# A change to a kernel

A Trainium2 kernel in raw Bass. Each change is traced through the code before it is run; then its result is given, and at the end why.

## The inputs

From the reference program:

~~~python
kernel_name = 'mk_seq_preln_d1_jaxref_r8_f879c2'
~~~

The reference program's inputs, by name, type and shape:

~~~text
L0_attn_x: float32 [8, 512, 128]
L0_attn_w_qkv: float32 [384, 128]
L0_attn_w_proj: float32 [128, 128]
L0_attn_q_norm_w: float32 [8]
L0_attn_k_norm_w: float32 [8]
L0_ffn_signatures_raw: float32 [64, 128]
L0_ffn_knot_values: float32 [8]
L0_ffn_temperature: float32 [1]
L0_ffn_compress_w1: float32 [128, 32]
L0_ffn_compress_b1: float32 [32]
L0_ffn_compress_w2: float32 [32, 2]
L0_ffn_compress_b2: float32 [2]
L0_ffn_spline_w1: float32 [64, 2, 16]
L0_ffn_spline_b1: float32 [64, 16]
L0_ffn_spline_w2: float32 [64, 16, 1]
L0_ffn_spline_b2: float32 [64, 1]
L0_ffn_directions: float32 [64, 128]
L0_ffn_norm_gamma: float32 [128]
L0_ffn_norm_beta: float32 [128]
L0_ffn_output_scale: float32 [1]
~~~

## The kernel

This version passes the check below. Parts that the changes do not touch are left out, as marked.

~~~python
from contextlib import ExitStack
import numpy as np
import concourse.bass as bass
from concourse import mybir
F32 = mybir.dt.float32
BF16 = mybir.dt.bfloat16
ALU = mybir.AluOpType
ACT = mybir.ActivationFunctionType
AX = mybir.AxisListType
P = 128
B, T, D = 8, 512, 128
H, HD = 16, 8
TT = T // P
NT = B * TT
NQ = H // 4
# ... lines 16 to 20 left out
SLOTS = 5
SW = 1024
VW = 32
# ... lines 24 to 29 stand in the diff
THETA = 32.0
# ... lines 31 to 34 left out
C_ID = 0
C_MASK = C_ID + P
C_COS = C_MASK + P
C_SIN = C_COS + TT * HD
C_STEP = C_SIN + TT * HD
C_J = C_STEP + KNOTS
C_PREF = C_J + KNOTS
# ... lines 42 to 44 left out
V_KW = V_QW + HD
V_KNOT = V_KW + HD
V_TEMP = V_KNOT + KNOTS
V_B1 = V_TEMP + 1
# ... lines 49 to 61 left out
def build(nc, x_d, wqkv_d, wproj_d, sig_d, cw1_d, tab_d, vec_d, const_d, out_d):
    with ExitStack() as ctx:
        def sb(name, shape, dt=F32):
            return ctx.enter_context(nc.sbuf_tensor(name, shape, dt))
        def psum(name, shape):
            return ctx.enter_context(nc.psum_tensor(name, shape, F32))
        def sem(name):
# ... lines 69 to 76 stand in the diff
        wproj = sb("wproj", [P, D])
        wsc = sb("wsc", [P, NSC])
        sig = sb("sig", [P, NTILE])
        sg = sb("sg", [P, 3, NTILE])
        csum = sb("csum", [P, 2, NCL])
# ... lines 82 to 88 stand in the diff
        xn = sb("xn", [P, TT, D])
        xnT = sb("xnT", [P, T])
        zqk = sb("zqk", [P, TT, 2 * D])
# ... lines 92 to 98 stand in the diff
        stq = sb("stq", [P, NQ, 2, T], BF16)
        stk = sb("stk", [P, NQ, 2, T], BF16)
        vaug = sb("vaug", [P, TT, H, VW])
        pt = sb("pt", [P, 2, SLOTS * SW])
# ... lines 103 to 114 stand in the diff
        wabs = sb("wabs", [P, 4])
# ... lines 116 to 118 left out
        nparts = sb("nparts", [P, TT * 4, NP])
# ... lines 120 to 126 stand in the diff
        mvc = sb("mvc", [P, NT, 2])
        lnrc = sb("lnrc", [P, 6, NT])
        psS = psum("psS", [P, 2, SW])
        psO = psum("psO", [P, 2, 512])
        psA = psum("psA", [P, 512])
        psC = psum("psC", [P, 512])
        scratch = nc.dram_tensor("stacks", [B, 2, H, 6, HD, T], BF16, kind="Internal").ap()
        (const_in, w_in, x0_in, x1_in, xr_in, out_done, scr_done,
         wsc_ready, rope_ready, zeros_ready,
# ... lines 136 to 146 stand in the diff
            "wsc_ready rope_ready zeros_ready "
# ... lines 148 to 181 stand in the diff
        ident = const[:, C_ID:C_ID + P]
        eps_ln = const[:, C_EPS:C_EPS + 1]
# ... lines 184 to 193 stand in the diff
            far = eng.value_load(beyond[0:1, 0:1], min_val=0, max_val=1)
            with eng.If(far > 0):
                main(True)
# ... lines 197 to 203 stand in the diff
        def _(sp):
            sp.dma_start(const[:, :], const_d).then_inc(const_in, 16)
            sp.dma_start(xs[:, 0], x_d[0].rearrange("(t p) d -> p t d", p=P)).then_inc(x0_in, 16)
            sp.dma_start(vec[:, :], vec_d.broadcast_to([P, NVEC])).then_inc(w_in, 16)
            sp.dma_start(wqkv[:, :], wqkv_d).then_inc(w_in, 16)
            sp.dma_start(xs[:, 1], x_d[1].rearrange("(t p) d -> p t d", p=P)).then_inc(x1_in, 16)
# ... lines 210 to 216 stand in the diff
                for qk, rows in enumerate((Q_PARTS, K_PARTS)):
                    sp.wait_ge(parts_done, i * 2 + (qk + 1))
                    for r in range(6):
                        sp.dma_start(scratch[i, qk, :, r], parts[:, qk, rows[r], :]).then_inc(scr_done, 16)
# ... lines 221 to 237 left out
            def body(b):
                k = place(b)
                if k < B - 1:
                    load_stacks(b + 1)
                if k < B - 2:
                    store_parts(b + 2)
# ... lines 244 to 251 left out
        def _(pe):
            def transposes(dst, srcs):
                for t, s in enumerate(srcs):
                    ins = nc.tensor.transpose(dst[:, t * P:(t + 1) * P], s, ident)
                return ins
# ... lines 257 to 263 left out
            def project(i, t):
                if t == 0:
                    pe.wait_ge(xnT_done, i + 1)
                else:
                    pe.wait_ge(z_copied, i * TT + t)
                nc.tensor.matmul(psA[:, 0:3 * D], xnT[:, t * P:(t + 1) * P], wqkv[:, :],
                                 start=True, stop=True).then_inc(z_done, 1)
            def qk_transposed(i, qk):
# ... lines 272 to 277 stand in the diff
                    pe.wait_ge(rest_done, 2 * i + 1)
                transposes(psA, [qkr[:, t, qk, :] for t in range(TT)]).then_inc(kt_done, 1)
            def maxima(b, j):
# ... lines 281 to 284 left out
                for e in range(4 * TT):
# ... lines 286 to 289 left out
                    bank = psS[:, j % 2, (e % 2) * 512:(e % 2) * 512 + 512]
# ... lines 291 to 337 left out
            def quad_transposed(b, j, free, value):
# ... lines 339 to 342 left out
                transposes(psC, [oT[:, j % 2, t * P:(t + 1) * P] for t in range(TT)]).then_inc(ot_done, 1)
            def heads_transposed(i):
                pe.wait_ge(on_done, (i + 1) * NQ)
                transposes(psC, [on[:, t, :] for t in range(TT)]).then_inc(op_done, 1)
# ... lines 347 to 353 stand in the diff
                pe.wait_ge(xf1_ready, i + 1)
                pe.wait_ge(free, value)
                transposes(psC, [xf1[:, t, :] for t in range(TT)]).then_inc(xt_done, 1)
# ... lines 357 to 365 stand in the diff
                    j = s // SLOTS
# ... lines 367 to 375 left out
                        scores(b + 1, jj, s % SLOTS)
# ... lines 377 to 406 stand in the diff
                            quad_transposed(b, 2, sc_copied, b)
# ... lines 408 to 414 stand in the diff
                    project(i, t)
# ... lines 416 to 421 left out
            def main(exact):
                if exact:
                    maxima(0, 0)
                for s in range(SLOTS):
# ... lines 426 to 448 stand in the diff
            def rsqrt_start(out, tmp, in_, scale, eps, log_sem, done_sem, i):
                nc.scalar.activation(tmp, in_, ACT.Ln, bias=eps, scale=scale).then_inc(log_sem, 1)
# ... lines 451 to 461 left out
            def copy_projected(i, t):
# ... lines 463 to 470 stand in the diff
                if s == 0 and later(b * NQ + j, 2):
# ... lines 472 to 477 stand in the diff
                for c in range(4):
# ... lines 479 to 481 left out
            def body(b, exact):
                k = place(b)
                for s in range(NQ * SLOTS):
                    j = s // SLOTS
                    jj = (j + 1) % NQ
                    if exact and s % SLOTS == 0:
                        if j < NQ - 1 and k < B:
                            load_shift(b, jj)
                        elif j == NQ - 1 and k < B - 1:
                            load_shift(b + 1, jj)
                    if j < NQ - 1 and k < B:
                        exponentials(b, jj, s % SLOTS)
# ... lines 494 to 514 stand in the diff
                copy_projected(0, t)
# ... lines 516 to 521 left out
            def main(exact):
                if exact:
                    load_shift(0, 0)
                for s in range(SLOTS):
# ... lines 526 to 548 stand in the diff
                rsqrt_start(lnrc[:, 1, c], lnrc[:, 0, c], mvc[:, c, 1], 1.0, eps_ln, ln3, r03, k)
        @block.vector
        def _(dve):
# ... lines 552 to 558 stand in the diff
                    ins.then_inc(prep_dve, 1)
                    dve.wait_ge(prep_dve, n[0])
# ... lines 561 to 590 left out
                half = HD // 2
                for qk in range(2):
# ... lines 593 to 596 left out
                    ins = ncv.tensor_tensor(swt[:, :, qk, half:HD], sin[:, :, half:HD],
# ... lines 598 to 674 left out
            def split(i, qk):
                dve.wait_ge(kt_done, 2 * i + (qk + 1))
                if qk == 0 and later(i, 1):
                    dve.wait_ge(scr_done, 12 * 16 * i)
                    dve.wait_ge(parts_done, 2 * i)
                ncv.tensor_copy(parts[:, qk, 0, :], psA[:, :]).then_inc(p1_done, 1)
                dve.wait_ge(p1_done, 2 * i + (qk + 1))
                ncv.tensor_tensor(rest[:, qk, :], psA[:, :], parts[:, qk, 0, :], ALU.subtract).then_inc(rest_done, 1)
                dve.wait_ge(rest_done, 2 * i + (qk + 1))
                ncv.tensor_copy(parts[:, qk, 1, :], rest[:, qk, :]).then_inc(p2_done, 1)
            def maxima(b, j):
                n = b * NQ + j
                for e in range(4 * TT):
# ... lines 688 to 691 left out
                    ncv.tensor_reduce(nmax[:, 0, qb * 4 + c:qb * 4 + c + 1],
                                      psS[:, j % 2, (e % 2) * 512:(e % 2) * 512 + (qb + 1) * P],
                                      axis=AX.X, op=ALU.max, negate=True).then_inc(smax_read, 1)
# ... lines 695 to 697 left out
                for r in range(NP):
                    if r < NP - 1:
# ... lines 700 to 702 left out
                        dst = nmax[:, 1, :] if r == 0 else nparts[:, :, 2]
                        ins = ncv.tensor_tensor(dst, nmax[:, r, :], nmax_b[:, r, :], ALU.subtract)
# ... lines 705 to 711 left out
            def copy_quad(b, j):
                n = b * NQ + j
                dve.wait_ge(pv_done, n + 1)
                if later(n, 2):
                    dve.wait_ge(ot_done, n - 1)
                ncv.tensor_copy(oT[:, j % 2, :], psO[:, j % 2, :]).then_inc(o_copied, 1)
            def normalise(b, j):
                n = b * NQ + j
                dve.wait_ge(ot_done, n + 1)
                o = psC[:, :].rearrange("p (t c w) -> p t c w", t=TT, w=VW)
                ncv.reciprocal(rec[:, :, :], o[:, :, :, HD]).then_inc(rec_done, 1)
                dve.wait_ge(rec_done, n + 1)
                if j == 0 and later(b, 1):
                    dve.wait_ge(op_done, b)
                ncv.tensor_tensor(on[:, :, 32 * j:32 * j + 32].rearrange("p t (c d) -> p t c d", d=HD),
                                  o[:, :, :, 0:HD], rec[:, :, :].unsqueeze(3).broadcast_to([P, TT, 4, HD]),
                                  ALU.mult).then_inc(on_done, 1)
# ... lines 729 to 732 left out
            def norm2_stats(i):
                dve.wait_ge(x1_done, i + 1)
                carry()
                stats(xs[:, i], st6b, mvb, stat2, mv2, i)
            def norm2(i):
# ... lines 738 to 743 left out
                for t in range(TT):
                    ins = ncv.tensor_scalar(xf1[:, t, :], xs[:, i, t, :], mvb[:, t, 0:1], lnrb[:, 4, t:t + 1],
                                            ALU.subtract, ALU.mult)
# ... lines 747 to 754 stand in the diff
                    j = s // SLOTS
                    jj = (j + 1) % NQ
                    if exact and s % SLOTS == 0:
                        if j < NQ - 1 and k < B:
# ... lines 759 to 789 stand in the diff
                    if s == 14:
# ... lines 791 to 794 left out
                    if s == 15 and k < B:
                        copy_quad(b, 2)
# ... lines 797 to 811 stand in the diff
            prepare()
# ... lines 813 to 837 left out
            def link(ins):
# ... lines 839 to 877 stand in the diff
            link(ncv.tensor_tensor(comp[:, :, :], comp[:, :, :],
# ... lines 879 to 906 stand in the diff
                    ins = ncv.bn_stats(st6c[:, t, :], xff[:, t, :])
# ... lines 908 to 931 left out
        def _(pool):
            ncg = nc.gpsimd
            one = const[:, C_J + 1:C_J + 2].unsqueeze(1)
# ... lines 935 to 941 left out
            def rotate_sin(i):
# ... lines 943 to 945 left out
                half = HD // 2
                for a, c in ((0, half), (half, 0)):
                    ins = ncg.tensor_tensor(b4[:, :, :, a:a + half], z4[:, :, :, c:c + half],
                                            sw[:, :, :, a:a + half].broadcast_to([P, 2 * TT, H, half]), ALU.mult)
                ins.then_inc(rope_b, 1)
            def split(i, qk):
                n = 2 * i + (qk + 1)
                pool.wait_ge(p2_done, n)
                ncg.tensor_tensor(parts[:, qk, 2, :], rest[:, qk, :], parts[:, qk, 1, :], ALU.subtract)\
                   .then_inc(parts_done, 1)
            def values(b, j):
# ... lines 957 to 967 stand in the diff
            def body(b):
# ... lines 969 to 987 stand in the diff
                rotate_sin(i)
# ... lines 989 to 1021 stand in the diff
# ... lines 1022 to 1067 left out
~~~

## The check

Each version is built for the chip and then run in the instruction-level simulator with its race detector on. The run must end, and the outputs must be finite and agree with the reference within bounds. A version can fail by a data race, a semaphore race, a deadlock, NaN or inf, wrong values, a read of memory that it has not written, or a refusal by the build. The simulator fills memory that was never written with NaN and refuses most reads of bytes that still belong to an earlier tile.

## Change 1, to the kernel above

~~~diff
--- before.py
+++ after.py
@@ -24,6 +24,8 @@
 NTILE, TPC, NCL = 64, 8, 8
 GRID, COMP, KNOTS = 16, 32, 8
 NSC = NCL + NTILE + COMP
+NG = TT * NCL
+LINKS = 23
 TABW = 4 * GRID + 1 + D
 EPS_LN, EPS_RMS = 1e-5, 1e-6
 SCALE = HD ** -0.5
@@ -69,8 +71,8 @@
             return ctx.enter_context(nc.semaphore(name))
         xs = sb("xs", [P, B, TT, D])
         xf = sb("xf", [P, B, TT, D])
-        sc = sb("sc", [P, NT, NSC])
-        vtok = sb("vtok", [P, B, TT, D])
+        sc = sb("sc", [P, TT, NSC])
+        vtok = sb("vtok", [P, 2, TT, D])
         const = sb("const", [P, NCONST])
         vec = sb("vec", [P, NVEC])
         wqkv = sb("wqkv", [P, 3 * D])
@@ -82,7 +84,7 @@
         cwt = sb("cwt", [P, TT, 2, HD])
         swt = sb("swt", [P, TT, 2, HD])
         wsq = sb("wsq", [P, 2, HD])
-        tab = sb("tab", [NTILE, TABW])
+        tab = sb("tab", [P, TABW])
         st6 = sb("st6", [P, TT, 6])
         mv = sb("mv", [P, TT, 2])
         lnr = sb("lnr", [P, 6, TT])
@@ -92,7 +94,6 @@
         sq = sb("sq", [P, TT, 2 * D])
         rr = sb("rr", [P, 6, TT * 2 * H])
         zn = sb("zn", [P, TT, 2 * D])
-        rb = sb("rb", [P, TT, 2 * D])
         qkr = sb("qkr", [P, TT, 2, D])
         parts = sb("parts", [P, 2, NP, T], BF16)
         rest = sb("rest", [P, 2, T])
@@ -103,12 +104,21 @@
         oT = sb("oT", [P, 2, T])
         rec = sb("rec", [P, TT, 4])
         on = sb("on", [P, TT, D])
-        onT = sb("onT", [P, T])
+        turned = sb("turned", [P, T])
         st6b = sb("st6b", [P, TT, 6])
         mvb = sb("mvb", [P, TT, 2])
         lnrb = sb("lnrb", [P, 6, TT])
         xf1 = sb("xf1", [P, TT, D])
-        xfT = sb("xfT", [P, T])
+        got = sb("got", [P, B, TT, TABW])
+        hid = sb("hid", [P, B, TT, COMP])
+        ex, u7, gate, eq, pref, hot_c, sel, hot_t = (
+            sb(n, [P, NG]) for n in "ex u7 gate eq pref hot_c sel hot_t".split())
+        step = sb("step", [P, NG, KNOTS])
+        cell = sb("cell", [P, NG, KNOTS - 1])
+        line = sb("line", [P, NG, KNOTS - 1])
+        best = sb("best", [P, TT])
+        hot = sb("hot", [P, TT, NTILE])
+        hotT = sb("hotT", [P, 2 * P])
         gap = sb("gap", [P, 1])
         ident_b = sb("ident_b", [P, P], BF16)
         mask_b = sb("mask_b", [P, P], BF16)
@@ -120,7 +130,6 @@
         shift = sb("shift", [4 * NP, T], BF16)
         nrt = sb("nrt", [P, 2])
         dk = sb("dk", [P, KNOTS - 1])
-        top = sb("top", [P, NT])
         comp = sb("comp", [P, 2, NT])
         mag = sb("mag", [P, NT])
         st6c = sb("st6c", [P, NT, 6])
@@ -136,11 +145,11 @@
          stat1, mv1, ln1, r01, nw1, xn_ready, t1_done, xnT_done, z_done, z_copied, sq_done,
          ss_done, lnq, rq0, nwq, rq_done, zn_done, rope_a, rope_b, qkr_done,
          kt_done, p1_done, rest_done, p2_done, parts_done,
-         s_ready, exp_done, masks_ready, v_ready, pv_done, o_copied, ot_done, rec_done, on_done,
+         s_ready, exp_done, masks_ready, v_moved, v_ready, pv_done, o_copied, ot_done, rec_done, on_done,
          op_done, onT_done, pr_done, x1_done,
          stat2, mv2, ln2, r02, nw2, xf1_ready, xf_stored, xt_done, xfT_done, sc_done, sc_copied,
          beyond_ready, smax_ready, smax_read, nmax_step, nmax_ready, shift_ps, shift_ready, shift_in,
-         prep_dve, tail_dve, tail_pool, ex_done, u7_ready, line_ready, sel_ready, hot_ready, hot_done,
+         prep_dve, tail_dve, tail_pool, ex_done, gate_step, u7_ready, line_step, line_ready, sel_ready, hot_ready, hot_done,
          hotT_ready, got_done, got_copied, hid_ready, gelu_done, prod_ready, cpre_ready, tanh_done,
          stat3, mv3, ln3, r03, nw3, yn_ready, ygb_ready, out_ready) = [sem(n) for n in (
             "const_in w_in x0_in x1_in xr_in out_done scr_done "
@@ -148,34 +157,23 @@
             "stat1 mv1 ln1 r01 nw1 xn_ready t1_done xnT_done z_done z_copied sq_done "
             "ss_done lnq rq0 nwq rq_done zn_done rope_a rope_b qkr_done "
             "kt_done p1_done rest_done p2_done parts_done "
-            "s_ready exp_done masks_ready v_ready pv_done o_copied ot_done rec_done on_done "
+            "s_ready exp_done masks_ready v_moved v_ready pv_done o_copied ot_done rec_done on_done "
             "op_done onT_done pr_done x1_done "
             "stat2 mv2 ln2 r02 nw2 xf1_ready xf_stored xt_done xfT_done sc_done sc_copied "
             "beyond_ready smax_ready smax_read nmax_step nmax_ready shift_ps shift_ready shift_in "
-            "prep_dve tail_dve tail_pool ex_done u7_ready line_ready sel_ready hot_ready hot_done "
+            "prep_dve tail_dve tail_pool ex_done gate_step u7_ready line_step line_ready sel_ready hot_ready hot_done "
             "hotT_ready got_done got_copied hid_ready gelu_done prod_ready cpre_ready tanh_done "
             "stat3 mv3 ln3 r03 nw3 yn_ready ygb_ready out_ready").split()]
         stack_in = [sem(f"stack_in{j}") for j in range(NQ)]
-        NG = NT * NCL
-        ptf = pt[:, :, :].rearrange("p a n -> p (a n)")
-        got = ptf[:, 0:NT * TABW].rearrange("p (t n) -> p t n", n=TABW)
-        step = ptf[:, 0:NG * KNOTS].rearrange("p (g k) -> p g k", k=KNOTS)
-        cell = ptf[:, 2048:2048 + NG * (KNOTS - 1)].rearrange("p (g k) -> p g k", k=KNOTS - 1)
-        line = ptf[:, 4096:4096 + NG * (KNOTS - 1)].rearrange("p (g k) -> p g k", k=KNOTS - 1)
-        hot = ptf[:, 8192:8192 + NT * NTILE].rearrange("p (t n) -> p t n", n=NTILE)
-        hotT = vtok[:, :, :, :].rearrange("p b t d -> p (b t d)")[0:NTILE, :]
-        zf = zqk[:, :, :].rearrange("p t d -> p (t d)")
-        sf = sq[:, :, :].rearrange("p t d -> p (t d)")
-        ex, u7, gate, eq = (zf[:, n * NG:(n + 1) * NG] for n in range(4))
-        pref, hot_c, sel, hot_t = (sf[:, n * NG:(n + 1) * NG] for n in range(4))
-        hid = zn[:, :, :].rearrange("p t (a n) -> p (t a) n", n=COMP)
-        prod0 = rb[:, :, :].rearrange("p t (a n) -> p (t a) n", n=COMP)
+        hidf = hid[:, :, :, :].rearrange("p b t n -> p (b t) n")
+        gotf = got[:, :, :, :].rearrange("p b t n -> p (b t) n")
+        prod0 = zn[:, :, :].rearrange("p t (a n) -> p (t a) n", n=COMP)
         prod1 = qkr[:, :, :, :].rearrange("p t k (a n) -> p (t k a) n", n=COMP)
         m01 = rest[:, :, :].rearrange("p a (t n) -> p a t n", n=GRID)
         xsf = xs[:, :, :, :].rearrange("p b t d -> p (b t) d")
         xff = xf[:, :, :, :].rearrange("p b t d -> p (b t) d")
         z4 = zn[:, :, :].rearrange("p t (k h d) -> p (t k) h d", k=2, h=H)
-        b4 = rb[:, :, :].rearrange("p t (k h d) -> p (t k) h d", k=2, h=H)
+        b4 = sq[:, :, :].rearrange("p t (k h d) -> p (t k) h d", k=2, h=H)
         q4 = qkr[:, :, :, :].rearrange("p t k (h d) -> p (t k) h d", h=H)
         cw = cwt[:, :, :, :].rearrange("p t k d -> p (t k) d").unsqueeze(2)
         sw = swt[:, :, :, :].rearrange("p t k d -> p (t k) d").unsqueeze(2)
@@ -184,10 +182,11 @@
         eps_rms = const[:, C_EPS + 1:C_EPS + 2]
         block = ctx.enter_context(nc.Block())
         def over_batches(eng, body):
-            body(0)
-            with eng.Fori(1, B - 3) as b:
+            for b in range(2):
                 body(b)
-            for b in range(B - 3, B + 1):
+            with eng.Fori(2, B - 3) as b:
+                body(b)
+            for b in range(B - 3, B + 2):
                 body(b)
         def either(eng, main):
             eng.wait_ge(beyond_ready, 1)
@@ -197,7 +196,7 @@
             with eng.Else():
                 main(False)
         def place(b):
-            return b if isinstance(b, int) else 1
+            return b if isinstance(b, int) else 2
         def later(i, n):
             return i >= n if isinstance(i, int) else True
         @block.sync
@@ -210,7 +209,8 @@
             sp.dma_start(sig[:, :], sig_d).then_inc(w_in, 16)
             sp.dma_start(wproj[:, :], wproj_d).then_inc(w_in, 16)
             sp.dma_start(wsc[:, NCL + NTILE:NSC], cw1_d).then_inc(w_in, 16)
-            sp.dma_start(tab[:, :], tab_d).then_inc(w_in, 16)
+            sp.dma_start(tab[0:NTILE, :], tab_d).then_inc(w_in, 16)
+            sp.dma_start(tab[NTILE:P, :], tab_d).then_inc(w_in, 16)
             for i in range(2, B):
                 sp.dma_start(xs[:, i], x_d[i].rearrange("(t p) d -> p t d", p=P)).then_inc(xr_in, 16)
             def store_parts(i):
@@ -272,6 +272,8 @@
                 if qk == 0:
                     pe.wait_ge(qkr_done, i + 1)
                     pe.wait_ge(z_copied, (i + 1 if later(i, 1) else 2) * TT)
+                    if later(i, 4):
+                        pe.wait_ge(got_copied, 2 * i - 6)
                     if isinstance(i, int) and i == 1:
                         pe.wait_ge(rest_done, 2)
                 else:
@@ -347,7 +349,7 @@
             def output_projection(i):
                 pe.wait_ge(onT_done, i + 1)
                 for t in range(TT):
-                    ins = nc.tensor.matmul(psC[:, t * D:(t + 1) * D], onT[:, t * P:(t + 1) * P], wproj[:, :],
+                    ins = nc.tensor.matmul(psC[:, t * D:(t + 1) * D], turned[:, t * P:(t + 1) * P], wproj[:, :],
                                            start=True, stop=True)
                 ins.then_inc(pr_done, 1)
             def router_transposed(i, free, value):
@@ -357,9 +359,29 @@
             def router_scores(i):
                 pe.wait_ge(xfT_done, i + 1)
                 for t in range(TT):
-                    ins = nc.tensor.matmul(psC[:, t * NSC:(t + 1) * NSC], xfT[:, t * P:(t + 1) * P], wsc[:, :],
+                    ins = nc.tensor.matmul(psC[:, t * NSC:(t + 1) * NSC], turned[:, t * P:(t + 1) * P], wsc[:, :],
                                            start=True, stop=True)
                 ins.then_inc(sc_done, 1)
+            def hot_transposed(i):
+                pe.wait_ge(hot_ready, i + 1)
+                if isinstance(i, int) and i >= B - 4:
+                    pe.wait_ge(rest_done, 2 * B)
+                else:
+                    pe.wait_ge(z_copied, (i + 5) * TT)
+                if later(i, 1):
+                    pe.wait_ge(got_copied, 2 * i)
+                transposes(psA, [hot[:, 2 * u:2 * u + 2, :].rearrange("p t n -> p (t n)") for u in range(2)])\
+                    .then_inc(hot_done, 1)
+            def gather(i, a):
+                if a == 0:
+                    pe.wait_ge(hotT_ready, i + 1)
+                else:
+                    pe.wait_ge(got_copied, 2 * i + 1)
+                half = slice(NTILE * a, NTILE * (a + 1))
+                for u in range(2):
+                    ins = nc.tensor.matmul(psA[:, u * 256:u * 256 + TABW], hotT[half, u * P:(u + 1) * P], tab[half, :],
+                                           start=True, stop=True)
+                ins.then_inc(got_done, 1)
             def body(b, exact):
                 k = place(b)
                 for s in range(NQ * SLOTS):
@@ -377,30 +399,35 @@
                     if s % SLOTS > 0 and k < B:
                         attend(b, j, (0, 2, 1, 3)[s % SLOTS - 1])
                     if k < B - 2:
-                        if s == 0:
+                        if s == 1:
                             norm_transposed(b + 2)
-                        if s in (2, 4, 6, 8):
-                            project(b + 2, s // 2 - 1)
-                        if s == 16:
+                        if s in (3, 5, 7, 9):
+                            project(b + 2, (s - 3) // 2)
+                        if s == 17:
                             qk_transposed(b + 2, 0)
-                        if s == 18:
+                        if s == 19:
                             qk_transposed(b + 2, 1)
-                    if s == 2 and k >= 1:
+                    if k >= 2:
+                        if s == 11:
+                            hot_transposed(b - 2)
+                        if s in (13, 15):
+                            gather(b - 2, (s - 13) // 2)
+                    if s == 2 and 1 <= k <= B:
                         quad_transposed(b - 1, 3, on_done, b * NQ - 1)
-                    if s == 5 and k >= 1:
+                    if s == 5 and 1 <= k <= B:
                         heads_transposed(b - 1)
-                    if s == 7 and k >= 1:
+                    if s == 7 and 1 <= k <= B:
                         output_projection(b - 1)
                     if s == 9 and k < B:
                         quad_transposed(b, 0, x1_done if k >= 1 else None, b)
                     if s == 12 and k < B:
                         quad_transposed(b, 1, on_done, b * NQ + 1)
-                    if s == 14 and k >= 1:
+                    if s == 14 and 1 <= k <= B:
                         if k < B:
                             router_transposed(b - 1, on_done, b * NQ + 2)
                         else:
                             router_transposed(b - 1, x1_done, b)
-                    if s == 16 and k >= 1:
+                    if s == 16 and 1 <= k <= B:
                         router_scores(b - 1)
                     if s == 18 and k < B:
                         if k >= 1:
@@ -408,7 +435,7 @@
                         else:
                             quad_transposed(b, 2, on_done, b * NQ + 2)
             pe.wait_ge(const_in, 16)
-            pe.wait_ge(w_in, 6 * 16)
+            pe.wait_ge(w_in, 7 * 16)
             for i in range(2):
                 norm_transposed(i)
                 for t in range(TT):
@@ -426,23 +453,6 @@
                     scores(0, 0, s)
                 over_batches(pe, lambda b: body(b, exact))
             either(pe, main)
-            pe.wait_ge(hot_ready, 1)
-            for q in range(NT // 4):
-                if q >= 2:
-                    pe.wait_ge(hotT_ready, q - 1)
-                bank = (psA, psC)[q % 2]
-                for t in range(4):
-                    ins = nc.tensor.transpose(bank[0:NTILE, t * P:(t + 1) * P], hot[:, 4 * q + t, :], ident)
-                ins.then_inc(hot_done, 1)
-            for q in range(NT // 2):
-                pe.wait_ge(hotT_ready, q // 2 + 1)
-                if q >= 4:
-                    pe.wait_ge(got_copied, q - 3)
-                for t in range(2):
-                    ins = nc.tensor.matmul(psS[:, (q % 4) // 2, (q % 2) * 512 + t * 256:(q % 2) * 512 + t * 256 + TABW],
-                                           hotT[:, (2 * q + t) * P:(2 * q + t + 1) * P], tab[:, :],
-                                           start=True, stop=True)
-                ins.then_inc(got_done, 1)
         @block.scalar
         def _(act):
             nc.scalar.preload_act_table_set("natural_log_exp_and_others")
@@ -463,8 +473,9 @@
                 act.wait_ge(z_done, i * TT + (t + 1))
                 if t == 0 and later(i, 1):
                     act.wait_ge(zn_done, i)
+                    act.wait_ge(v_moved, i)
                 nc.scalar.activation(zqk[:, t, :], psA[:, 0:2 * D], ACT.Copy)
-                nc.scalar.activation(vtok[:, i, t, :], psA[:, 2 * D:3 * D], ACT.Copy).then_inc(z_copied, 1)
+                nc.scalar.activation(vtok[:, 0, t, :], psA[:, 2 * D:3 * D], ACT.Copy).then_inc(z_copied, 1)
             def exponentials(b, j, s):
                 g = b * (NQ * SLOTS) + (j * SLOTS + s)
                 act.wait_ge(s_ready, g + 1)
@@ -472,6 +483,23 @@
                     act.wait_ge(pv_done, b * NQ + (j - 1))
                 nc.scalar.activation(pt[:, j % 2, s * SW:(s + 1) * SW], psS[:, (j * SLOTS + s) % 2, :],
                                      ACT.Exp).then_inc(exp_done, 1)
+            def gate_exp(i, r):
+                if r == 0:
+                    act.wait_ge(sc_copied, i + 1)
+                    if later(i, 1):
+                        act.wait_ge(u7_ready, 2 * i)
+                    nc.scalar.activation(ex[:, :].rearrange("p (t c) -> p t c", c=NCL), sc[:, :, 0:NCL], ACT.Exp,
+                                         scale=nrt[:, 0:1]).then_inc(ex_done, 1)
+                else:
+                    act.wait_ge(sel_ready, i + 1)
+                    nc.scalar.activation(ex[:, :], sel[:, :], ACT.Exp, scale=nrt[:, 0:1]).then_inc(ex_done, 1)
+            def copy_hot(i):
+                act.wait_ge(hot_done, i + 1)
+                nc.scalar.activation(hotT[:, :], psA[:, 0:2 * P], ACT.Copy).then_inc(hotT_ready, 1)
+            def copy_got(i, a):
+                act.wait_ge(got_done, 2 * i + (a + 1))
+                src = psA[:, :].rearrange("p (t n) -> p t n", t=2)
+                nc.scalar.activation(got[:, i, a:TT:2, :], src[:, :, 0:TABW], ACT.Copy).then_inc(got_copied, 1)
             def load_shift(b, j):
                 n = b * NQ + j
                 act.wait_ge(shift_ready, n + 1)
@@ -494,21 +522,30 @@
                     elif j == NQ - 1 and k < B - 1:
                         exponentials(b + 1, jj, s % SLOTS)
                     if k < B - 2:
-                        if s in (2, 4, 6, 8):
-                            copy_projected(b + 2, s // 2 - 1)
-                        if s == 10:
+                        if s in (3, 5, 7, 9):
+                            copy_projected(b + 2, (s - 3) // 2)
+                        if s == 11:
                             norm_heads(b + 2)
+                    if k >= 2:
+                        if s == 4:
+                            gate_exp(b - 2, 1)
+                        if s == 12:
+                            copy_hot(b - 2)
+                        if s in (13, 15):
+                            copy_got(b - 2, (s - 13) // 2)
                     if k < B - 3 and s == 15:
                         norm1(b + 3)
-                    if k >= 1:
+                    if 1 <= k <= B:
                         if s == 6:
                             act.wait_ge(op_done, b)
-                            nc.scalar.activation(onT[:, :], psC[:, :], ACT.Copy).then_inc(onT_done, 1)
+                            nc.scalar.activation(turned[:, :], psC[:, :], ACT.Copy).then_inc(onT_done, 1)
                         if s == 11:
                             norm2(b - 1)
                         if s == 15:
                             act.wait_ge(xt_done, b)
-                            nc.scalar.activation(xfT[:, :], psC[:, :], ACT.Copy).then_inc(xfT_done, 1)
+                            nc.scalar.activation(turned[:, :], psC[:, :], ACT.Copy).then_inc(xfT_done, 1)
+                        if s == 18:
+                            gate_exp(b - 1, 0)
             act.wait_ge(const_in, 16)
             norm1(0)
             for t in range(TT):
@@ -526,23 +563,10 @@
                     exponentials(0, 0, s)
                 over_batches(act, lambda b: body(b, exact))
             either(act, main)
-            act.wait_ge(sc_copied, B)
-            nc.scalar.activation(ex.rearrange("p (t c) -> p t c", c=NCL), sc[:, :, 0:NCL], ACT.Exp,
-                                 scale=nrt[:, 0:1]).then_inc(ex_done, 1)
-            act.wait_ge(sel_ready, 1)
-            nc.scalar.activation(ex, sel, ACT.Exp, scale=nrt[:, 0:1]).then_inc(ex_done, 1)
-            act.wait_ge(hid_ready, 1)
-            nc.scalar.activation(hid, hid, ACT.Gelu).then_inc(gelu_done, 1)
-            for q in range(NT // 4):
-                act.wait_ge(hot_done, q + 1)
-                nc.scalar.activation(hotT[:, q * 4 * P:(q + 1) * 4 * P], (psA, psC)[q % 2][0:NTILE, :], ACT.Copy)\
-                  .then_inc(hotT_ready, 1)
+            act.wait_ge(hid_ready, B)
+            nc.scalar.activation(hidf, hidf, ACT.Gelu).then_inc(gelu_done, 1)
             act.wait_ge(cpre_ready, 1)
             nc.scalar.activation(comp[:, :, :], comp[:, :, :], ACT.Tanh).then_inc(tanh_done, 1)
-            for q in range(NT // 2):
-                act.wait_ge(got_done, q + 1)
-                src = psS[:, (q % 4) // 2, (q % 2) * 512:(q % 2) * 512 + 512].rearrange("p (t n) -> p t n", t=2)
-                nc.scalar.activation(got[:, 2 * q:2 * q + 2, :], src[:, :, 0:TABW], ACT.Copy).then_inc(got_copied, 1)
             for k in range(NT // G):
                 act.wait_ge(mv3, k + 1)
                 c = slice(k * G, (k + 1) * G)
@@ -552,7 +576,7 @@
             ncv = nc.vector
             def prepare():
                 dve.wait_ge(const_in, 16)
-                dve.wait_ge(w_in, 6 * 16)
+                dve.wait_ge(w_in, 7 * 16)
                 n = [0]
                 def link(ins):
                     n[0] += 1
@@ -747,8 +771,56 @@
                 ins.then_inc(xf1_ready, 1)
             def copy_scores(i):
                 dve.wait_ge(sc_done, i + 1)
-                ncv.tensor_copy(sc4[:, i], psC[:, 0:TT * NSC]).then_inc(sc_copied, 1)
-            sc4 = sc[:, :, :].rearrange("p (b t) n -> p b (t n)", b=B)
+                if later(i, 1):
+                    dve.wait_ge(hid_ready, i)
+                    dve.wait_ge(ex_done, 2 * i)
+                ncv.tensor_copy(sc[:, :, :].rearrange("p t n -> p (t n)"), psC[:, 0:TT * NSC]).then_inc(sc_copied, 1)
+            def link(ins, i, n):
+                ins.then_inc(gate_step, 1)
+                dve.wait_ge(gate_step, i * LINKS + n)
+            def gates_start(i, r):
+                n = r * 12
+                dve.wait_ge(ex_done, 2 * i + (r + 1))
+                link(ncv.tensor_scalar(ex[:, :], ex[:, :], 1.0, None, ALU.add), i, n + 1)
+                link(ncv.reciprocal(gate[:, :], ex[:, :]), i, n + 2)
+                ncv.tensor_scalar(u7[:, :], gate[:, :], float(KNOTS - 1), None, ALU.mult).then_inc(u7_ready, 1)
+            def gates_finish(i, r, dst):
+                n = r * 12
+                shape = [P, NG, KNOTS]
+                dve.wait_ge(u7_ready, 2 * i + (r + 1))
+                link(ncv.tensor_tensor(step[:, :, :], u7[:, :].unsqueeze(2).broadcast_to(shape),
+                                       const[:, C_STEP:C_STEP + KNOTS].unsqueeze(1).broadcast_to(shape),
+                                       ALU.is_ge), i, n + 3)
+                link(ncv.tensor_tensor(cell[:, :, :], step[:, :, 0:KNOTS - 1], step[:, :, 1:KNOTS], ALU.subtract),
+                     i, n + 4)
+                dve.wait_ge(line_ready, 2 * i + (r + 1))
+                link(ncv.tensor_tensor(cell[:, :, :], cell[:, :, :], line[:, :, :], ALU.mult), i, n + 5)
+                link(ncv.tensor_reduce(gate[:, :], cell[:, :, :], axis=AX.X, op=ALU.add), i, n + 6)
+                g3, e3, p3, d3 = (a[:, :].rearrange("p (t c) -> p t c", c=NCL) for a in (gate, eq, pref, dst))
+                each = best[:, :].unsqueeze(2).broadcast_to([P, TT, NCL])
+                link(ncv.tensor_reduce(best[:, :], g3, axis=AX.X, op=ALU.max), i, n + 7)
+                link(ncv.tensor_tensor(e3, g3, each, ALU.is_ge), i, n + 8)
+                link(ncv.tensor_tensor(p3, e3, const[:, C_PREF:C_PREF + 8].unsqueeze(1).broadcast_to([P, TT, NCL]),
+                                       ALU.mult), i, n + 9)
+                link(ncv.tensor_reduce(best[:, :], p3, axis=AX.X, op=ALU.max), i, n + 10)
+                link(ncv.tensor_tensor(d3, p3, each, ALU.is_equal), i, n + 11)
+            def choose_cluster(i):
+                gates_finish(i, 0, hot_c)
+                c3 = hot_c[:, :].rearrange("p (t c) -> p t c", c=NCL)
+                s4 = step[:, :, :].rearrange("p (t a) c -> p t a c", t=TT)
+                link(ncv.tensor_tensor(s4, sc[:, :, NCL:NCL + NTILE].rearrange("p t (c a) -> p t a c", c=NCL),
+                                       c3.unsqueeze(2).broadcast_to([P, TT, TPC, NCL]), ALU.mult), i, 12)
+                ncv.tensor_reduce(sel[:, :].rearrange("p (t a) -> p t a", a=TPC), s4, axis=AX.X, op=ALU.add)\
+                   .then_inc(sel_ready, 1)
+            def choose_tile(i):
+                gates_finish(i, 1, hot_t)
+                c3 = hot_c[:, :].rearrange("p (t c) -> p t c", c=NCL)
+                t3 = hot_t[:, :].rearrange("p (t c) -> p t c", c=NCL)
+                if later(i, 1):
+                    dve.wait_ge(hot_done, i)
+                ncv.tensor_tensor(hot[:, :, :].rearrange("p t (c a) -> p t c a", c=NCL),
+                                  c3.unsqueeze(3).broadcast_to([P, TT, NCL, TPC]),
+                                  t3.unsqueeze(2).broadcast_to([P, TT, NCL, TPC]), ALU.mult).then_inc(hot_ready, 1)
             def body(b, exact):
                 k = place(b)
                 for s in range(NQ * SLOTS):
@@ -759,31 +831,38 @@
                             maxima(b, jj)
                         elif j == NQ - 1 and k < B - 1:
                             maxima(b + 1, jj)
-                    if s == 0 and k >= 1:
+                    if s == 0 and 1 <= k <= B:
                         copy_quad(b - 1, 3)
-                    if s == 1 and k < B - 2:
+                    if s == 1 and k >= 2:
+                        choose_cluster(b - 2)
+                    if s == 2 and k < B - 2:
                         copy_norm(b + 2)
-                    if s == 3 and k >= 1:
+                    if s == 3 and 1 <= k <= B:
                         normalise(b - 1, 3)
                     if s == 5:
                         if k < B:
                             copy_quad(b, 0)
                         if k < B - 2:
                             head_sums(b + 2, 0)
-                    if s == 8 and k >= 1:
+                    if s == 6 and k >= 2:
+                        gates_start(b - 2, 1)
+                    if s == 8 and 1 <= k <= B:
                         residual(b - 1)
                     if s == 9:
+                        if 1 <= k <= B:
+                            norm2_stats(b - 1)
+                        if k >= 2:
+                            choose_tile(b - 2)
+                    if s == 10:
+                        if k < B:
+                            normalise(b, 0)
+                            copy_quad(b, 1)
                         if k < B - 2:
                             head_sums(b + 2, 1)
-                        if k >= 1:
-                            norm2_stats(b - 1)
-                    if s == 10 and k < B:
-                        normalise(b, 0)
-                        copy_quad(b, 1)
-                    if s == 11 and k < B - 2:
+                    if s == 12 and k < B - 2:
                         head_norm(b + 2)
                         rotate_cos(b + 2)
-                    if s == 12 and k >= 1:
+                    if s == 12 and 1 <= k <= B:
                         norm2(b - 1)
                     if s == 13 and k < B:
                         normalise(b, 1)
@@ -797,15 +876,17 @@
                     if s == 16 and k < B - 3:
                         norm1(b + 3)
                     if s == 17:
-                        if k >= 1:
+                        if 1 <= k <= B:
                             copy_scores(b - 1)
-                        if k < B - 2:
-                            split(b + 2, 0)
+                    if s == 18 and k < B - 2:
+                        split(b + 2, 0)
                     if s == 19:
+                        if 1 <= k <= B:
+                            gates_start(b - 1, 0)
+                        if k < B:
+                            normalise(b, 2)
                         if k < B - 2:
                             split(b + 2, 1)
-                        if k < B:
-                            normalise(b, 2)
             norm1_stats(0)
             norm1(0)
             copy_norm(0)
@@ -839,39 +920,6 @@
                 n[0] += 1
                 ins.then_inc(tail_dve, 1)
                 dve.wait_ge(tail_dve, n[0])
-            def first_of_largest(src, dst):
-                g3, e3, p3, d3 = (a.rearrange("p (t c) -> p t c", c=NCL) for a in (src, eq, pref, dst))
-                link(ncv.tensor_reduce(top[:, :], g3, axis=AX.X, op=ALU.max))
-                link(ncv.tensor_tensor(e3, g3, top[:, :].unsqueeze(2).broadcast_to([P, NT, NCL]), ALU.is_ge))
-                link(ncv.tensor_tensor(p3, e3, const[:, C_PREF:C_PREF + 8].unsqueeze(1).broadcast_to([P, NT, NCL]),
-                                       ALU.mult))
-                link(ncv.tensor_reduce(top[:, :], p3, axis=AX.X, op=ALU.max))
-                link(ncv.tensor_tensor(d3, p3, top[:, :].unsqueeze(2).broadcast_to([P, NT, NCL]), ALU.is_equal))
-            def calibrate(r):
-                dve.wait_ge(ex_done, r + 1)
-                link(ncv.tensor_scalar(ex, ex, 1.0, None, ALU.add))
-                link(ncv.reciprocal(gate, ex))
-                ncv.tensor_scalar(u7, gate, float(KNOTS - 1), None, ALU.mult).then_inc(u7_ready, 1)
-                dve.wait_ge(u7_ready, r + 1)
-                link(ncv.tensor_tensor(step, u7.unsqueeze(2).broadcast_to([P, NG, KNOTS]),
-                                       const[:, C_STEP:C_STEP + KNOTS].unsqueeze(1).broadcast_to([P, NG, KNOTS]),
-                                       ALU.is_ge))
-                link(ncv.tensor_tensor(cell, step[:, :, 0:KNOTS - 1], step[:, :, 1:KNOTS], ALU.subtract))
-                dve.wait_ge(line_ready, r + 1)
-                link(ncv.tensor_tensor(line, line,
-                                       vec[:, V_KNOT:V_KNOT + KNOTS - 1].unsqueeze(1).broadcast_to([P, NG, KNOTS - 1]),
-                                       ALU.add))
-                link(ncv.tensor_tensor(cell, cell, line, ALU.mult))
-                link(ncv.tensor_reduce(gate, cell, axis=AX.X, op=ALU.add))
-            calibrate(0)
-            first_of_largest(gate, hot_c)
-            s4 = step[:, :, :].rearrange("p (t a) c -> p t a c", t=NT)
-            c3 = hot_c.rearrange("p (t c) -> p t c", c=NCL)
-            t3 = hot_t.rearrange("p (t c) -> p t c", c=NCL)
-            link(ncv.tensor_tensor(s4, sc[:, :, NCL:NCL + NTILE].rearrange("p t (c a) -> p t a c", c=NCL),
-                                   c3.unsqueeze(2).broadcast_to([P, NT, TPC, NCL]), ALU.mult))
-            ncv.tensor_reduce(sel.rearrange("p (t a) -> p t a", a=TPC), s4, axis=AX.X, op=ALU.add)\
-               .then_inc(sel_ready, 1)
             dve.wait_ge(prod_ready, 2)
             ncv.tensor_reduce(comp[:, 0, :], prod0, axis=AX.X, op=ALU.add)
             link(ncv.tensor_reduce(comp[:, 1, :], prod1, axis=AX.X, op=ALU.add))
@@ -879,28 +927,23 @@
                                    vec[:, V_B2:V_B2 + 2].unsqueeze(2).broadcast_to([P, 2, NT]), ALU.add))
             cpre = ncv.tensor_copy(mag[:, :], comp[:, 0, :])
             cpre.then_inc(cpre_ready, 1)
-            calibrate(1)
-            first_of_largest(gate, hot_t)
-            ncv.tensor_tensor(hot[:, :, :].rearrange("p t (c a) -> p t c a", c=NCL),
-                              c3.unsqueeze(3).broadcast_to([P, NT, NCL, TPC]),
-                              t3.unsqueeze(2).broadcast_to([P, NT, NCL, TPC]), ALU.mult).then_inc(hot_ready, 1)
             dve.wait_ge(tanh_done, 1)
-            dve.wait_ge(got_copied, NT // 2)
-            w1 = got[:, :, 0:2 * GRID].rearrange("p t (a n) -> p a t n", a=2)
+            dve.wait_ge(got_copied, 2 * B)
+            w1 = gotf[:, :, 0:2 * GRID].rearrange("p t (a n) -> p a t n", a=2)
             for a in range(2):
                 ins = ncv.tensor_tensor(m01[:, a], w1[:, a], comp[:, a, :].unsqueeze(2).broadcast_to([P, NT, GRID]),
                                         ALU.mult)
             link(ins)
             link(ncv.tensor_tensor(m01[:, 0], m01[:, 0], m01[:, 1], ALU.add))
-            link(ncv.tensor_tensor(m01[:, 0], m01[:, 0], got[:, :, 2 * GRID:3 * GRID], ALU.add))
+            link(ncv.tensor_tensor(m01[:, 0], m01[:, 0], gotf[:, :, 2 * GRID:3 * GRID], ALU.add))
             link(ncv.tensor_scalar(m01[:, 0], m01[:, 0], 0.0, None, ALU.max))
-            link(ncv.tensor_tensor(m01[:, 1], m01[:, 0], got[:, :, 3 * GRID:4 * GRID], ALU.mult))
+            link(ncv.tensor_tensor(m01[:, 1], m01[:, 0], gotf[:, :, 3 * GRID:4 * GRID], ALU.mult))
             link(ncv.tensor_reduce(mag[:, :], m01[:, 1], axis=AX.X, op=ALU.add))
-            link(ncv.tensor_tensor(mag[:, :], mag[:, :], got[:, :, 4 * GRID], ALU.add))
+            link(ncv.tensor_tensor(mag[:, :], mag[:, :], gotf[:, :, 4 * GRID], ALU.add))
             link(ncv.tensor_scalar(mag[:, :], mag[:, :], vec[:, V_OS:V_OS + 1], None, ALU.mult))
             def spline_out(k):
                 c = slice(k * G, (k + 1) * G)
-                direction = got[:, c, 4 * GRID + 1:TABW]
+                direction = gotf[:, c, 4 * GRID + 1:TABW]
                 link(ncv.tensor_tensor(direction, direction, mag[:, c].unsqueeze(2).broadcast_to([P, G, D]), ALU.mult))
                 link(ncv.tensor_tensor(xff[:, c, :], xff[:, c, :], direction, ALU.add))
                 for t in range(k * G, (k + 1) * G):
@@ -957,11 +1000,35 @@
                 if later(b, 1):
                     pool.wait_ge(pv_done, b * NQ + (j - (NQ - 1)))
                 else:
-                    pool.wait_ge(z_copied, TT)
-                v = vtok[:, b, :, 32 * j:32 * j + 32].rearrange("p t (c d) -> p t c d", d=HD)
+                    pool.wait_ge(v_moved, 1)
+                v = vtok[:, 1, :, 32 * j:32 * j + 32].rearrange("p t (c d) -> p t c d", d=HD)
                 ncg.tensor_tensor(vaug[:, :, 4 * j:4 * j + 4, 0:HD], v,
                                   one.unsqueeze(1).broadcast_to([P, TT, 4, HD]), ALU.mult)\
                    .then_inc(v_ready, 1)
+            def move_values(i):
+                pool.wait_ge(z_copied, (i + 1) * TT)
+                if later(i, 1):
+                    pool.wait_ge(v_ready, i * NQ)
+                ncg.tensor_tensor(vtok[:, 1], vtok[:, 0], one.broadcast_to([P, TT, D]), ALU.mult).then_inc(v_moved, 1)
+            def lines(i, r):
+                n = 2 * (2 * i + r)
+                shape = [P, NG, KNOTS - 1]
+                pool.wait_ge(u7_ready, 2 * i + (r + 1))
+                ncg.tensor_tensor(line[:, :, :], u7[:, :].unsqueeze(2).broadcast_to(shape),
+                                  const[:, C_J:C_J + KNOTS - 1].unsqueeze(1).broadcast_to(shape), ALU.subtract)\
+                   .then_inc(line_step, 1)
+                pool.wait_ge(line_step, n + 1)
+                ncg.tensor_tensor(line[:, :, :], line[:, :, :], dk[:, :].unsqueeze(1).broadcast_to(shape), ALU.mult)\
+                   .then_inc(line_step, 1)
+                pool.wait_ge(line_step, n + 2)
+                ncg.tensor_tensor(line[:, :, :], line[:, :, :],
+                                  vec[:, V_KNOT:V_KNOT + KNOTS - 1].unsqueeze(1).broadcast_to(shape), ALU.add)\
+                   .then_inc(line_ready, 1)
+            def hidden(i):
+                pool.wait_ge(sc_copied, i + 1)
+                ncg.tensor_tensor(hid[:, i], sc[:, :, NCL + NTILE:NSC],
+                                  vec[:, V_B1:V_B1 + COMP].unsqueeze(1).broadcast_to([P, TT, COMP]), ALU.add)\
+                   .then_inc(hid_ready, 1)
             def store_xf(i):
                 pool.wait_ge(xf1_ready, i + 1)
                 ncg.tensor_tensor(xf[:, i], xf1[:, :, :], one.broadcast_to([P, TT, D]), ALU.mult).then_inc(xf_stored, 1)
@@ -969,19 +1036,28 @@
                 k = place(b)
                 if 1 <= k < B:
                     values(b, 3)
+                if k >= 2:
+                    lines(b - 2, 0)
                 if k < B - 1:
+                    move_values(b + 1)
                     values(b + 1, 0)
+                if k >= 2:
+                    lines(b - 2, 1)
+                if k < B - 1:
                     values(b + 1, 1)
                 if k < B - 2:
                     rotate_sin(b + 2)
-                if k >= 1:
+                if 1 <= k <= B:
                     store_xf(b - 1)
                 if k < B - 1:
                     values(b + 1, 2)
+                if 1 <= k <= B:
+                    hidden(b - 1)
                 if k < B - 2:
                     split(b + 2, 0)
                     split(b + 2, 1)
             pool.wait_ge(rope_ready, 1)
+            move_values(0)
             for j in range(NQ):
                 values(0, j)
             for i in range(2):
@@ -989,33 +1065,18 @@
                 split(i, 0)
                 split(i, 1)
             over_batches(pool, body)
-            pool.wait_ge(sc_copied, B)
-            ncg.tensor_tensor(hid, sc[:, :, NCL + NTILE:NSC],
-                              vec[:, V_B1:V_B1 + COMP].unsqueeze(1).broadcast_to([P, NT, COMP]), ALU.add)\
-               .then_inc(hid_ready, 1)
-            def lines(r):
-                pool.wait_ge(u7_ready, r + 1)
-                shape = [P, NG, KNOTS - 1]
-                ncg.tensor_tensor(line, u7.unsqueeze(2).broadcast_to(shape),
-                                  const[:, C_J:C_J + KNOTS - 1].unsqueeze(1).broadcast_to(shape), ALU.subtract)\
-                   .then_inc(tail_pool, 1)
-                pool.wait_ge(tail_pool, r + 1)
-                ncg.tensor_tensor(line, line, dk[:, :].unsqueeze(1).broadcast_to(shape), ALU.mult)\
-                   .then_inc(line_ready, 1)
-            lines(0)
             pool.wait_ge(gelu_done, 1)
             for a, prod in enumerate((prod0, prod1)):
                 w2 = vec[:, V_W2 + a * COMP:V_W2 + (a + 1) * COMP]
-                ncg.tensor_tensor(prod, hid, w2.unsqueeze(1).broadcast_to([P, NT, COMP]), ALU.mult)\
+                ncg.tensor_tensor(prod, hidf, w2.unsqueeze(1).broadcast_to([P, NT, COMP]), ALU.mult)\
                    .then_inc(prod_ready, 1)
-            lines(1)
             for k in range(NT // G):
                 c = slice(k * G, (k + 1) * G)
                 pool.wait_ge(yn_ready, k + 1)
                 ncg.tensor_tensor(xff[:, c, :], xff[:, c, :],
                                   vec[:, V_GAM:V_GAM + D].unsqueeze(1).broadcast_to([P, G, D]), ALU.mult)\
                    .then_inc(tail_pool, 1)
-                pool.wait_ge(tail_pool, 3 + k)
+                pool.wait_ge(tail_pool, k + 1)
                 ncg.tensor_tensor(xff[:, c, :], xff[:, c, :],
                                   vec[:, V_BET:V_BET + D].unsqueeze(1).broadcast_to([P, G, D]), ALU.add)\
                    .then_inc(ygb_ready, 1)
~~~

### Trace

1. The hunks in order.
   - Constants: `NG` = TT*NCL = 32, `LINKS` = 23.
   - Buffers: `sc` becomes [P, 4, 104], `vtok` becomes [P, 2, 4, 128], `tab` gets 128 partitions. `rb` goes, with `b4` now on `sq`. `onT` and `xfT` become `turned`. `got`, `hid`, `ex`..`hot_t`, `step`, `cell`, `line`, `best`, `hot` and `hotT` become real tensors. `top` goes.
   - Semaphores: `v_moved`, `gate_step` and `line_step` are added. `sel_ready`, `hot_ready`, `u7_ready` and others become per batch.
   - `over_batches` runs bodies 0, 1, a loop over 2..4, then 5..9. `place` gives 2 for a register.
   - SP loads `tab` twice, so `w_in` reaches 7*16.
   - PE: `hot_transposed` and `gather` on psA, shifted slots, tail gathers removed.
   - ACT: `v_moved` wait, `gate_exp`, `copy_hot`, `copy_got`, shifted slots.
   - DVE: gates inside the body, tail calibration removed.
   - Pool: `move_values`, `lines`, `hidden`, and `values` reading `vtok[:, 1]`.

2. Space. Growth: got 24704, hid 4096, eight small arrays 1024, step 1024, cell and line 1792, hot and hotT 2048, best 16, about 34.7 kB. Removed: sc 11648, vtok 12288, rb 4096, one transposed buffer 2048, top 128, about 30.2 kB. Net growth is about 4.5 kB; the total cannot be formed because some allocations are left out.

3. Do the loop bounds cover every batch? Gates of batch i run in body i+2, so i = 7 needs body 9, and `range(B - 3, B + 2)` ends at 9. The register bodies are 2, 3, 4, where `k >= 2`, `k < B - 3` and `1 <= k <= B` all hold; b+3 reaches 7. Body 9 is kept out of old work by the printed `k <= B` guards. DVE lines 791-794 are left out.

4. psA rotation. In body b PE issues `project(b+2)` at s 3..9, `hot_transposed(b-2)` at 11, gathers at 13 and 15, `qk_transposed` at 17 and 19.
   - Body 2, i = 0: the wait is z_copied >= 20, the count after projecting batch 4; correct.
   - Body 5, i = 3: z_copied >= 32, after batch 7.
   - Body 6, i = 4: rest_done >= 16, after all splits.
   - `qk_transposed(i)` waits `got_copied, 2 * i - 6`: for i = 4 that is 2, both gathers of batch 0. For i = 2, 3 the wait is absent, as no gather has run.
   - `gather(i, 0)` waits hotT_ready, so ACT has finished reading the transposes; `gather(i, 1)` waits got_copied 2i+1. This closes.

5. Gather indices. Transposing `hot[:, 2u:2u+2]` puts token tile 2u on rows 0-63 and 2u+1 on rows 64-127. Half a of `hotT` against half a of `tab` gives tile 2u+a, and `got[:, i, a:TT:2, :]` stores u at a+2u. Two blocks at columns 0 and 256, 193 wide, fit one 512-column bank. The row tiles 0 and 64 are separated by got_copied, as the Trainium skill's PSUM page requires for different row tiles. Both `tab` halves are covered by w_in 112.

6. Gate counters. `gates_start(i,0)` links 1, 2; `choose_cluster` 3..12; `gates_start(i,1)` 13, 14; `choose_tile` 15..23. That is 23, and the order is s19 of body b-1, then s1, s6, s9 of body b. `line_step` gains two per call and waits n+1, n+2 with n = 2(2i+r). Does the later `def link(ins)` shadow the three-argument one? The helpers run during the loop, which comes before the tail; the tail calls only the one-argument form. The line with DVE's loop call is left out.

7. Reuse of gate buffers. `copy_scores(i)` waits hid_ready i and ex_done 2i; the DVE read of `sc` by `choose_cluster(i-1)` is linked before that. `u7` is rewritten only after line_ready is awaited in `gates_finish`. `sel` is rewritten after ex_done 2i+2. `hot` waits hot_done i. `line` is rewritten only after a new u7_ready, behind link n+5. All close.

8. `turned`. ACT's write at s 15 follows `norm2`, whose chain goes through x1_done and the residual that consumes pr_done; part of that is left out. The next s 6 write follows `gate_exp(b-1, 0)`, which waits sc_copied, behind the router matmuls. Nothing printed contradicts it. `b4` on `sq` rests on head_sums lines left out.

9. `vtok`. ACT writes half 0: `copy_projected(i)` waits v_moved i, so `move_values(i-1)` has read it. Half 1 is overwritten by `move_values(i)`, which waits `v_ready, i * NQ`, so the four `values(i-1, j)` have read it. Write-after-read closes in both halves.

10. What orders the read after the write of half 1? Pool issues `move_values(b + 1)` and then immediately `values(b + 1, 0)`. The first ends with `.then_inc(v_moved, 1)`. The second, in full, waits in the `later(b, 1)` branch only for `pv_done, b * NQ + (j - (NQ - 1))`; only the `else` branch waits `v_moved, 1`.
   - Batch 0: the prologue runs `move_values(0)`, then `values(0, j)` with v_moved >= 1. Ordered.
   - Body 0: `move_values(1)`, then `values(1, 0)` waits pv_done >= 1, which is attention of quad (0, 0) on PE. That depends on `values(0, 0)`, not on `move_values(1)`.
   - Body 2: `values(3, 0)` waits pv_done >= 9, quad (2, 0). The same gap.
   - Last, body 6: `values(7, 0)` waits pv_done >= 25. The same gap.

11. Could another wait cover it? v_moved is otherwise awaited only by ACT in `copy_projected`; that reaches z_copied for the following batch, which Pool does not await between these two instructions. For `values(1, 0)` the instructions are adjacent except for the pv_done wait. Does Pool order itself? The Trainium skill's GPSIMD page says completion gates what waits on an instruction's semaphore and does not hold back the next Pool instruction. Its measured stale reads are for partitions of another core; here both operations are elementwise on the same partitions, so the silicon hazard it measured is not this one. The kernel nevertheless separates dependent Pool operations with semaphores, as in `lines` with `line_step` and the tail with `tail_pool`, and the language requires same-engine waits often. A checker that demands completion sees an unordered write and read of `vtok[:, 1]`.

12. Deadlock. Pool in body b needs u7 of round 0 from the previous body, then round 1 from DVE s 6, which needs ACT s 4 and DVE s 1; DVE s 1 needs `lines(b-2, 0)`, already issued. `values(b+1, 0)` needs only quad (b, 0), from PE's early slots. ACT s 3 needs `move_values(b+1)`, which precedes `lines(b-2, 1)`. No cycle appears.

13. Weighing: psA, gate counts, buffer reuse and liveness close on printed lines. The one open place is step 10, met in body 0 on every schedule: the write by `move_values(1)` and the read by `values(1, 0)` have no semaphore between them. The forecast is a data race on `vtok[:, 1]`, the remaining doubt being whether the detector accepts Pool's own order for same-partition work.

Verdict before the run: it fails with a data race (chance of passing: 22 in 100).

### Result

The version failed with a data race.

~~~text
RaceCondition: Single-core race (core 0)
READ(vtok) without proper synchronization with prior op WRITE(vtok) which is Pool instruction #23, but this READ is only synchronized with Pool instructions through #20.
Prior Instruction I-11283 :  PL TensorTensor wait:S[v_ready]>=4 out=[dt.float32@vtok_set+512:[[1024, 128], [1, 512]]] in=[dt.float32@vtok_set:[[1024, 128], [1, 512]], dt.float32@const_set+329:[[346, 128], [0, 4], [0, 128]]] op=AluOpType.mult  update:S[v_moved]++1
Current Instruction I-11285 :  PL TensorTensor wait:S[pv_done]>=1 out=[dt.float32@vaug_set:[[2048, 128], [512, 4], [32, 4], [1, 8]]] in=[dt.float32@vtok_set+512:[[1024, 128], [128, 4], [1, 32]], dt.float32@const_set+329:[[346, 128], [0, 4], [0, 4], [0, 8]]] op=AluOpType.mult  update:S[v_ready]++1
~~~

## Trying a fix

Step 10 found this fault. The prior write, Pool #23, is `move_values(1)`, since it waits `v_ready` >= 4. The current read is `values(1, 0)`, since it waits only `pv_done` >= 1 and reaches Pool #20. Each batch must wait for its own `v_moved` count.

~~~diff
--- before.py
+++ after.py
@@ -1000,6 +1000,5 @@
                 if later(b, 1):
                     pool.wait_ge(pv_done, b * NQ + (j - (NQ - 1)))
-                else:
-                    pool.wait_ge(v_moved, 1)
+                pool.wait_ge(v_moved, b + 1)
                 v = vtok[:, 1, :, 32 * j:32 * j + 32].rearrange("p t (c d) -> p t c d", d=HD)
                 ncg.tensor_tensor(vaug[:, :, 4 * j:4 * j + 4, 0:HD], v,
~~~

`move_values(b)` makes `v_moved` b + 1 and precedes every `values(b, j)`, so the wait orders all four reads in prologue, loop and last bodies and adds no cycle. The next increment comes later on Pool, behind `v_ready`. Batch 0 still waits for 1. No space or count changes. The remaining risk is a later fault that this early race hid, likely in shared `sq`, whose partners are left out, or the gate buffers. Chance of passing: 77 in 100.

The patched version passed the check.

The run confirms that the wait closes the race and that no fault hid behind it in the check; the patched version was not run on a chip. The patch cures the fault with a real completion wait and keeps the whole change. It gives up only the overlap of `values(b, 0)` with the end of its own copy. For j of 1 to 3 the count is already reached. No other printed place needs the same repair.

## Why change 1 failed

The deciding rule comes from the message: for the checker, program order on Pool does not order a read after a write; a completion wait or an explicit drain must cover it. Before the change ACT wrote `vtok[:, b]`, and it did so ahead of the exponentials for quad (b - 1, 0). The `pv_done` wait therefore likely covered that write too; the lines of `attend` are left out.

Harm on a chip is unclear. Both operands start at partition 0, so each core reads what it wrote itself, and the GPSIMD page measures stale reads only for a different core's partitions.

The trace in hindsight. Step 10 decided it: it quotes both branches of `values` and finds the exact pair and the count that the message prints. Recounted, 9 for body 2, 25 for body 6, the 23 links, the `z_copied` values 20 and 32, and the 34704 and 30208 bytes all hold. The doubt left in step 13, whether the checker accepts Pool's own order on the same partitions, is settled: it does not. Step 8 rested partly on left-out lines for `turned` and `sq`, and steps 3 and 6 noted unseen DVE lines. The patched version keeps those parts and passed, so the check raised nothing there. The trace named no second fault, and the run showed none.

To carry over. When a change puts a staging copy on the same Pool queue as its reader, check that in every branch of the reader, not only the prologue's, some wait that proves the copy's completion for that batch, for example through the copy's own count, or an explicit drain comes between the copy and the read. A wait on a semaphore whose awaited count does not depend on that copy, as `pv_done` here, does not cover it.
